# Three rounds of graph message passing with two layer normalisations

A Trainium2 kernel in raw Bass, and a series of changes to it. Each change is traced through the code, then its result is given.

The edges are cut into tiles of 128, and a path of steps, each a tile and a node block, is built first and kept in `path`, `code` and `srcn`. In each of three rounds a loop of `ITERS` passes handles four groups of eight steps: indirect DMAs gather source rows into `msg`, the vector engine builds one-hot tiles in `hot`, the tensor engine multiplies them into `ps`, and the vector engine adds the results into `sums`. A second loop over pairs of node blocks transposes the rows in `cur`, mixes them with the block sums through the weights, and writes `xa` or `xb`. Rounds 0 and 2 end with a normalisation over the features. The engines are ordered only by hand-written semaphores, among them `staged`, `gathered`, `marked`, `summed`, `added`, `rows_in`, `copied`, `mixed` and `block_done`.

## The inputs

The reference program's inputs, by name, type and shape:

~~~text
x: float32 [12500, 64]
src: int32 [400000]
dst: int32 [400000]
edge_attr_64: float32 [400000, 64]
L0_gnn_W_fc: float32 [128, 64]
L0_gnn_b_fc: float32 [64]
L0_gnn_W_res: float32 [64, 64]
L0_gnn_b_res: float32 [64]
L1_gnn_Wm1: float32 [64, 64]
L1_gnn_bm1: float32 [64]
L1_gnn_We1: float32 [64, 64]
L1_gnn_be1: float32 [64]
L1_gnn_Ws1: float32 [64, 64]
L1_gnn_bs1: float32 [64]
L1_gnn_Wm2: float32 [64, 64]
L1_gnn_bm2: float32 [64]
L1_gnn_We2: float32 [64, 64]
L1_gnn_be2: float32 [64]
L1_gnn_Ws2: float32 [64, 64]
L1_gnn_bs2: float32 [64]
~~~

## The kernel

This version passes the check below.

~~~python
from contextlib import ExitStack
import concourse.bass as bass
from concourse import mybir
F32 = mybir.dt.float32
I32 = mybir.dt.int32
ALU = mybir.AluOpType
ACT = mybir.ActivationFunctionType
ENG = mybir.EngineType
AX = mybir.AxisListType
P = 128
EPS = 1e-5
def gnn_program(nc, x, src, dst, edge_attr, W_fc, b_fc, W_res, b_res,
                Wm1, bm1, We1, be1, Ws1, bs1, Wm2, bm2, We2, be2, Ws2, bs2, out):
    N, D = x.shape
    E = src.shape[0]
    TILES = E // P
    BLOCKS = -(-N // P)
    FULL, REST = N // P, N % P
    NPAD = BLOCKS * P
    STEPS = TILES + BLOCKS - 1
    G = 8
    NG = 4
    ITERS = -(-STEPS // (G * NG))
    SG = -(-ITERS * G * NG // P)
    SPAD = SG * P
    TP = 125
    TC = TILES // TP
    FAR = 1.0e6
    assert TILES * P == E and TP * TC == TILES and 0 < REST < P and BLOCKS % 2 == 0
    ctx = ExitStack()
    with ctx:
        def sb(name, shape, dt=F32):
            return ctx.enter_context(nc.sbuf_tensor(name, shape, dt))
        def sem(name):
            return ctx.enter_context(nc.semaphore(name))
        def sems(name, n):
            return [sem(f"{name}{i}") for i in range(n)]
        x_pad = nc.dram_tensor("x_pad", [NPAD, D], F32).ap()
        x1_tab = nc.dram_tensor("x1_tab", [NPAD, D], F32).ap()
        h_tab = nc.dram_tensor("h_tab", [NPAD, D], F32).ap()
        leave_dram = nc.dram_tensor("leave_dram", [TILES], F32).ap()
        path_dram = nc.dram_tensor("path_dram", [2, SPAD], I32).ap()
        sums = sb("sums", [P, NPAD])
        code = sb("code", [P, SPAD])
        srcn = sb("srcn", [P, SPAD])
        msg = sb("msg", [P, NG * G, 2 * D])
        hot = sb("hot", [P, NG * G, P])
        idx = sb("idx", [P, NG * G], I32)
        xa = sb("xa", [P, BLOCKS, D])
        xb = sb("xb", [P, BLOCKS, D])
        ident = sb("ident", [P, P])
        lane = sb("lane", [P, P])
        ones = sb("ones", [P, 1])
        zpad = sb("zpad", [P - REST, D])
        path = sb("path", [1, 2, SPAD], I32)
        deg = sb("deg", [P, BLOCKS])
        rdeg = sb("rdeg", [P, BLOCKS])
        mean = sb("mean", [P, BLOCKS])
        var = sb("var", [P, BLOCKS])
        rstd = sb("rstd", [P, BLOCKS])
        sdev = sb("sdev", [P, BLOCKS])
        epst = sb("epst", [P, 1])
        tile_no = sb("tile_no", [TP, TC])
        leave = sb("leave", [TP, TC])
        blk = sb("blk", [TP, TC], I32)
        step_no = sb("step_no", [P, SG])
        left = sb("left", [P, SG])
        tb = sb("tb", [P, 2, 32])
        tidx = sb("tidx", [P, SG], I32)
        shift = sb("shift", [P, SG])
        past = sb("past", [P, SG])
        tbT = sb("tbT", [64, P], I32)
        wa = sb("wa", [D + 1, 2 * D])
        wbot = sb("wbot", [D, D])
        wme = [sb(f"wme{i}", [2 * D, D]) for i in range(2)]
        ws = [sb(f"ws{i}", [D + 1, D]) for i in range(2)]
        bme = [sb(f"bme{i}", [P, 2, D]) for i in range(2)]
        cur = sb("cur", [P, 2, D])
        curT = sb("curT", [D + 1, 2, P])
        blkT = sb("blkT", [P, 2, P])
        tmp = sb("tmp", [P, 3, D])
        dst_tm = xa[:, :, :].rearrange("p b d -> p (b d)")[0:TP, 0:TC * P].bitcast(I32)
        leave_all = xb[:, :, :].rearrange("p b d -> p (b d)")[:, 0:TILES]
        junk = xb[:, :, :].rearrange("p b d -> p (b d)")[:, TILES:2 * TILES]
        srows = msg[:, :, :].rearrange("p s d -> p (s d)")[:, 0:SPAD].bitcast(I32)
        drows = hot[:, :, :].rearrange("p s d -> p (s d)")[:, 0:SPAD].bitcast(I32)
        srcf = xa[:, :, :].rearrange("p b d -> p (b d)")[:, 0:SPAD]
        relf = sums[:, 0:SPAD]
        ps = ctx.enter_context(nc.psum_tensor("ps", [P, 8, 512], F32))
        s_const = sem("s_const")
        s_dst_in = sem("s_dst_in")
        s_w = sem("s_w")
        s_xpad = sem("s_xpad")
        s_prep = sem("s_prep")
        s_leave = sem("s_leave")
        s_leave_in = sem("s_leave_in")
        s_srows = sem("s_srows")
        s_drows = sem("s_drows")
        s_prT = sem("s_prT")
        s_prC = sem("s_prC")
        s_path = sem("s_path")
        s_path_in = sem("s_path_in")
        s_zero = sem("s_zero")
        staged = [sems(f"staged{r}_", NG) for r in range(3)]
        claimed = [sem(f"claimed{r}") for r in range(3)]
        gathered = [sems(f"gathered{r}_", NG) for r in range(3)]
        ea_in = sems("ea_in", NG)
        marked = [sems(f"marked{r}_", NG) for r in range(3)]
        summed = [sems(f"summed{r}_", NG) for r in range(3)]
        added = [sems(f"added{r}_", NG) for r in range(3)]
        rows_in = [sems(f"rows_in{r}_", 2) for r in range(3)]
        turning = [sem(f"turning{r}") for r in range(3)]
        turned = [sems(f"turned{r}_", 2) for r in range(3)]
        copied = [sems(f"copied{r}_", 2) for r in range(3)]
        mixed = [sems(f"mixed{r}_", 2) for r in range(3)]
        block_done = [sems(f"block_done{r}_", 2) for r in range(3)]
        s_link = [sem(f"s_link{r}") for r in range(3)]
        s_sqrt = sem("s_sqrt")
        s_norm = sem("s_norm")
        s_store = sems("s_store", 3)
        block = ctx.enter_context(nc.Block())
        def group_cols(i, q):
            return bass.ds(i * (G * NG) + q * G, G)
        @block.sync
        def _(sp):
            sp.dma_start(dst_tm, dst.rearrange("(p t e) -> p (t e)", p=TP, e=P)).then_inc(s_dst_in, 16)
            loads = [(wa[0:D, 0:D], W_fc[0:D, :]), (wa[0:D, D:2 * D], W_res),
                     (wa[D:D + 1, 0:D], b_fc.rearrange("(a n) -> a n", a=1)),
                     (wa[D:D + 1, D:2 * D], b_res.rearrange("(a n) -> a n", a=1)),
                     (wbot[:, :], W_fc[D:2 * D, :])]
            for c, (wm, we, s_, bm, be, bs) in enumerate(((Wm1, We1, Ws1, bm1, be1, bs1),
                                                          (Wm2, We2, Ws2, bm2, be2, bs2))):
                loads += [(wme[c][0:D, :], wm), (wme[c][D:2 * D, :], we), (ws[c][0:D, :], s_),
                          (ws[c][D:D + 1, :], bs.rearrange("(a n) -> a n", a=1)),
                          (bme[c][:, 0, :], bm.rearrange("(a n) -> a n", a=1).to_broadcast([P, D])),
                          (bme[c][:, 1, :], be.rearrange("(a n) -> a n", a=1).to_broadcast([P, D]))]
            assert len(loads) == LOADS
            for to, frm in loads:
                sp.dma_start(to, frm).then_inc(s_w, 16)
            sp.dma_start(x_pad[0:N, :], x).then_inc(s_xpad, 16)
            sp.wait_ge(s_const, 1)
            sp.dma_start(x_pad[N:NPAD, :], zpad[:, :]).then_inc(s_xpad, 16)
            sp.wait_ge(s_prep, LEAVE_DONE)
            sp.dma_start(leave_dram.rearrange("(p t) -> p t", p=TP), leave[:, :]).then_inc(s_leave, 16)
            sp.wait_ge(s_leave, 16)
            sp.dma_start(leave_all, leave_dram.rearrange("(a t) -> a t", a=1).to_broadcast([P, TILES]))\
              .then_inc(s_leave_in, 16)
            sp.wait_ge(s_prC, TB_COPIED)
            for j in range(2):
                sp.dma_start(path_dram[j].rearrange("(g p) -> g p", p=P), tbT[32 * j:32 * j + SG, :])\
                  .then_inc(s_path, 16)
            sp.wait_ge(s_path, 32)
            sp.dma_start(path[:, :, :], path_dram.rearrange("(a j) s -> a j s", a=1)).then_inc(s_path_in, 16)
            sp.wait_ge(s_path_in, 16)
            ea = edge_attr.rearrange("(t e) d -> t e d", e=P)
            sp.wait_ge(s_prC, PREP_COPIED)
            with sp.Fori(0, ITERS) as i:
                for q in range(NG):
                    _, tiles = nc.values_load_multi_w_load_instructions(
                        path[0:1, 0, group_cols(i, q)], engines=(ENG.SP,), min_val=0, max_val=TILES - 1,
                        skip_runtime_bounds_check_because="clamped to TILES - 1 when the path was made")
                    sp.wait_ge(summed[0][q], i * 2 + 1)
                    for k in range(G):
                        sp.dma_start(msg[:, q * G + k, D:2 * D],
                                     ea[bass.ds(tiles[k], 1), :, :].rearrange("t e d -> (t e) d"))\
                          .then_inc(ea_in[q], 16)
            for r, table in enumerate((x_pad, x1_tab, h_tab)):
                rows = table.rearrange("(b p) d -> b p d", p=P)
                if r == 0:
                    sp.wait_ge(s_xpad, 32)
                else:
                    sp.wait_ge(s_store[r - 1], 16)
                with sp.Fori(0, BLOCKS // 2) as i:
                    for h in range(2):
                        sp.wait_ge(block_done[r][h], i + 1)
                        sp.dma_start(cur[:, h, :], rows[bass.ds(i * 2 + h, 1), :, :]
                                     .rearrange("b p d -> (b p) d")).then_inc(rows_in[r][h], 16)
                if r == 0:
                    sp.wait_ge(s_norm, NORMED)
                    sp.dma_start(x1_tab.rearrange("(b p) d -> p b d", p=P), xa[:, :, :]).then_inc(s_store[0], 16)
                elif r == 1:
                    for h in range(2):
                        sp.wait_ge(block_done[1][h], BLOCKS // 2 + 1)
                    sp.dma_start(h_tab.rearrange("(b p) d -> p b d", p=P), xb[:, :, :]).then_inc(s_store[1], 16)
                else:
                    sp.wait_ge(s_norm, 2 * NORMED)
                    sp.dma_start(out[0:FULL * P, :].rearrange("(b p) d -> p b d", p=P), xa[:, 0:FULL, :])\
                      .then_inc(s_store[2], 16)
                    sp.dma_start(out[FULL * P:N, :], xa[0:REST, FULL, :]).then_inc(s_store[2], 16)
                    sp.wait_ge(s_store[2], 32)
        @block.gpsimd
        def _(pool):
            pool.memset(zpad[:, :], 0.0).then_inc(s_const, 1)
            pool.memset(ident[:, :], 0.0).then_inc(s_const, 1)
            pool.iota(tile_no[:, :], [[1, TC]], base=0, channel_multiplier=TC,
                      allow_small_or_imprecise_dtypes=True).then_inc(s_const, 1)
            pool.iota(step_no[:, :], [[P, SG]], base=0, channel_multiplier=1,
                      allow_small_or_imprecise_dtypes=True).then_inc(s_const, 1)
            pool.iota(lane[:, :], [[1, P]], base=0, channel_multiplier=0,
                      allow_small_or_imprecise_dtypes=True).then_inc(s_const, 1)
            pool.memset(ones[:, :], 1.0).then_inc(s_const, 1)
            pool.memset(epst[:, :], EPS).then_inc(s_const, 1)
            pool.wait_ge(s_const, 2)
            pool.affine_select(out=ident[:, :], in_=ident[:, :], compare_op=ALU.not_equal, fill=1.0,
                               base=0, pattern=[[-1, P]], channel_multiplier=1).then_inc(s_const, 1)
            pool.wait_ge(s_prep, PATH_DONE)
            for g in range(SG):
                at = bass.IndirectOffsetOnAxis(ap=tidx[:, g:g + 1], axis=0)
                pool.indirect_dma_start(drows[:, g * P:(g + 1) * P], None,
                                        dst.rearrange("(t e) -> t e", e=P), at).then_inc(s_drows, 16)
            for g in range(SG):
                at = bass.IndirectOffsetOnAxis(ap=tidx[:, g:g + 1], axis=0)
                pool.indirect_dma_start(srows[:, g * P:(g + 1) * P], None,
                                        src.rearrange("(t e) -> t e", e=P), at).then_inc(s_srows, 16)
            for r, table in enumerate((x, x1_tab, h_tab)):
                if r == 0:
                    pool.wait_ge(s_prC, PREP_COPIED)
                else:
                    pool.wait_ge(s_store[r - 1], 16)
                with pool.Fori(0, ITERS) as i:
                    for q in range(NG):
                        pool.wait_ge(staged[r][q], i + 1)
                        pool.sem_inc(claimed[r], 1)
                        for k in range(G):
                            s = q * G + k
                            pool.indirect_dma_start(msg[:, s, 0:D], None, table,
                                                    bass.IndirectOffsetOnAxis(ap=idx[:, s:s + 1], axis=0))\
                                .then_inc(gathered[r][q], 16)
        @block.tensor
        def _(pe):
            for free in [*(x for r in range(3) for x in summed[r] + mixed[r])]:
                pe.sem_inc(free, 1)
            pe.wait_ge(s_const, CONSTS)
            pe.wait_ge(s_prep, PATH_DONE)
            pe.transpose(ps[0:64, 7, 0:P], tb[:, :, :].rearrange("p j g -> p (j g)"), ident[:, :])\
              .then_inc(s_prT, 1)
            n = 0
            for which, ready in ((relf, REL_DONE), (srcf, SRC_DONE)):
                pe.wait_ge(s_prep, ready)
                for g0 in range(0, SG, 4):
                    gs = range(g0, min(g0 + 4, SG))
                    if n >= 4:
                        pe.wait_ge(s_prC, 1 + n - 3)
                    for g in gs:
                        last = pe.transpose(ps[:, n % 4, (g - g0) * P:(g - g0 + 1) * P],
                                            which[:, g * P:(g + 1) * P], ident[:, :])
                    last.then_inc(s_prT, 1)
                    n += 1
            pe.wait_ge(s_prC, PREP_COPIED)
            pe.wait_ge(s_w, 16 * LOADS)
            for r in range(3):
                M = 2 * D if r == 0 else D
                with pe.Fori(0, ITERS) as i:
                    for q in range(NG):
                        pe.wait_ge(marked[r][q], i + 1)
                        pe.wait_ge(gathered[r][q], (i + 1) * (16 * G))
                        if r == 0:
                            pe.wait_ge(ea_in[q], (i + 1) * (16 * G))
                        if q >= 2:
                            pe.wait_ge(added[r][q - 2], i * G + (G + 1))
                        else:
                            pe.wait_ge(added[r][q + 2], i * G + 1)
                        for k in range(G):
                            s = q * G + k
                            bank, col = 2 * (q % 2) + k // 4, k % 4
                            if r == 0:
                                nc.tensor.matmul(ps[:, 4 + bank, col:col + 1], hot[:, s, :], ones[:, :],
                                                 start=True, stop=True)
                            last = nc.tensor.matmul(ps[0:M, bank, col * P:(col + 1) * P],
                                                    msg[:, s, 0:M], hot[:, s, :], start=True, stop=True)
                            if k % 4 == 3:
                                last.then_inc(summed[r][q], 1)
                with pe.Fori(0, BLOCKS // 2) as i:
                    for h in range(2):
                        pe.wait_ge(rows_in[r][h], i * 16 + 16)
                        pe.sem_inc(turning[r], 1)
                        pe.transpose(ps[0:D, h, 0:P], cur[:, h, :], ident[:, :]).then_inc(turned[r][h], 1)
                        pe.wait_ge(copied[r][h], i * 2 + 2)
                        pe.wait_ge(block_done[r][h], i + 1)
                        if r == 0:
                            nc.tensor.matmul(ps[:, 2 + h, 0:2 * D], curT[:, h, :], wa[:, :], start=True, stop=True)
                            nc.tensor.matmul(ps[:, 4 + h, 0:D], blkT[0:D, h, :], wbot[:, :],
                                             start=True, stop=True).then_inc(mixed[r][h], 1)
                        else:
                            nc.tensor.matmul(ps[:, 2 + h, 0:D], blkT[:, h, :], wme[r - 1][:, :],
                                             start=True, stop=False)
                            nc.tensor.matmul(ps[:, 2 + h, 0:D], curT[:, h, :], ws[r - 1][:, :],
                                             start=False, stop=True).then_inc(mixed[r][h], 1)
        @block.scalar
        def _(act):
            act.wait_ge(s_prT, 1)
            act.activation(tbT[:, :], ps[0:64, 7, 0:P], ACT.Copy).then_inc(s_prC, 1)
            n = 0
            for which in (code, srcn):
                for g0 in range(0, SG, 4):
                    g1 = min(g0 + 4, SG)
                    act.wait_ge(s_prT, n + 2)
                    act.activation(which[:, g0 * P:g1 * P], ps[:, n % 4, 0:(g1 - g0) * P], ACT.Copy)\
                       .then_inc(s_prC, 1)
                    n += 1
            act.wait_ge(s_prC, PREP_COPIED)
            for r in range(3):
                with act.Fori(0, ITERS) as i:
                    for q in range(NG):
                        act.wait_ge(summed[r][q], i * 2 + 1)
                        nc.scalar.activation(idx[:, q * G:(q + 1) * G], srcn[:, group_cols(i, q)], ACT.Copy)\
                            .then_inc(staged[r][q], 1)
                for q in range(NG):
                    act.wait_ge(added[r][q], ITERS * G + 1)
                with act.Fori(0, BLOCKS // 2) as i:
                    for h in range(2):
                        act.wait_ge(mixed[r][h], i + 1)
                        nc.scalar.activation(blkT[:, h, :], sums[:, bass.ds((i * 2 + h) * P, P)], ACT.Copy)\
                            .then_inc(copied[r][h], 1)
                        act.wait_ge(turned[r][h], i + 1)
                        nc.scalar.activation(curT[0:D, h, :], ps[0:D, h, 0:P], ACT.Copy).then_inc(copied[r][h], 1)
                if r != 1:
                    act.wait_ge(s_norm, (r // 2) * NORMED + 5)
                    nc.scalar.activation(sdev[:, :], var[:, :], ACT.Sqrt, bias=epst[:, :], scale=1.0 / D)\
                        .then_inc(s_sqrt, 1)
        @block.vector
        def _(dve):
            count = [0]
            def prep(ins):
                count[0] += 1
                ins.then_inc(s_prep, 1)
                dve.wait_ge(s_prep, count[0])
            for free in [*(x for r in range(3) for x in added[r] + block_done[r])]:
                dve.sem_inc(free, 1)
            dve.wait_ge(s_dst_in, 16)
            dve.wait_ge(s_const, CONSTS)
            prep(nc.vector.tensor_single_scalar(blk[:, :], dst_tm.rearrange("p (t e) -> p t e", e=P)[:, :, P - 1],
                                                P.bit_length() - 1, op=ALU.arith_shift_right))
            prep(nc.vector.tensor_tensor(leave[:, :], blk[:, :], tile_no[:, :], ALU.add))
            assert count[0] == LEAVE_DONE
            dve.wait_ge(s_leave_in, 16)
            for g in range(SG):
                prep(nc.vector.tensor_scalar(junk, leave_all, step_no[:, g:g + 1], 0.0, ALU.is_lt, ALU.add,
                                             accum_out=left[:, g:g + 1]))
            prep(nc.vector.memset(tb[:, :, :], 0.0))
            prep(nc.vector.tensor_scalar(tb[:, 0, 0:SG], left[:, :], float(TILES - 1), None, ALU.min))
            prep(nc.vector.tensor_copy(tidx[:, :], tb[:, 0, 0:SG]))
            prep(nc.vector.tensor_tensor(tb[:, 1, 0:SG], step_no[:, :], left[:, :], ALU.subtract))
            prep(nc.vector.tensor_scalar(tb[:, 1, 0:SG], tb[:, 1, 0:SG], float(BLOCKS - 1), None, ALU.min))
            prep(nc.vector.tensor_scalar(past[:, :], left[:, :], float(TILES), -FAR, ALU.is_ge, ALU.mult))
            prep(nc.vector.scalar_tensor_tensor(shift[:, :], tb[:, 1, 0:SG], float(P), past[:, :],
                                                ALU.mult, ALU.add))
            assert count[0] == PATH_DONE, count[0]
            dve.wait_ge(s_drows, 16 * SG)
            prep(nc.vector.tensor_tensor(relf.rearrange("p (g e) -> p g e", e=P),
                                         drows.rearrange("p (g e) -> p g e", e=P),
                                         shift[:, :].unsqueeze(2).to_broadcast([P, SG, P]), ALU.subtract))
            assert count[0] == REL_DONE
            dve.wait_ge(s_srows, 16 * SG)
            prep(nc.vector.tensor_copy(srcf, srows))
            assert count[0] == SRC_DONE
            prep(nc.vector.memset(deg[:, :], 0.0))
            prep(nc.vector.memset(curT[D:D + 1, :, :], 1.0))
            dve.wait_ge(s_w, 16 * LOADS)
            for c in range(2):
                prep(nc.vector.tensor_tensor(bme[c][:, 0, :], bme[c][:, 0, :], bme[c][:, 1, :], ALU.add))
            dve.wait_ge(s_path_in, 16)
            dve.wait_ge(s_prC, PREP_COPIED)
            for r in range(3):
                M = 2 * D if r == 0 else D
                nc.vector.memset(sums[0:M, :], 0.0).then_inc(s_zero, 1)
                dve.wait_ge(s_zero, r + 1)
                with dve.Fori(0, ITERS) as i:
                    for q in range(NG):
                        dve.wait_ge(summed[r][q], i * 2 + 1)
                        nc.vector.tensor_tensor(
                            hot[:, q * G:(q + 1) * G, :],
                            code[:, group_cols(i, q)].unsqueeze(2).to_broadcast([P, G, P]),
                            lane[:, :].unsqueeze(1).to_broadcast([P, G, P]), ALU.is_equal)\
                            .then_inc(marked[r][q], 1)
                        _, blocks = nc.values_load_multi_w_load_instructions(
                            path[0:1, 1, group_cols(i, q)], engines=(ENG.DVE,), min_val=0, max_val=BLOCKS - 1,
                            skip_runtime_bounds_check_because="clamped to BLOCKS - 1 when the path was made")
                        for k in range(G):
                            if k % 4 == 0:
                                dve.wait_ge(summed[r][q], i * 2 + (k // 4 + 2))
                            if k:
                                dve.wait_ge(added[r][q], i * G + (k + 1))
                            elif q:
                                dve.wait_ge(added[r][q - 1], i * G + (G + 1))
                            else:
                                dve.wait_ge(added[r][NG - 1], i * G + 1)
                            b = blocks[k]
                            bank, col = 2 * (q % 2) + k // 4, k % 4
                            if r == 0:
                                nc.vector.tensor_tensor(deg[:, bass.ds(b, 1)], deg[:, bass.ds(b, 1)],
                                                        ps[:, 4 + bank, col:col + 1], ALU.add)
                            at = sums[0:M, bass.ds(b * P, P)]
                            nc.vector.tensor_tensor(
                                at, at, ps[0:M, bank, col * P:(col + 1) * P], ALU.add)\
                                .then_inc(added[r][q], 1)
                for q in range(NG):
                    dve.wait_ge(added[r][q], ITERS * G + 1)
                linked = [0]
                if r == 0:
                    nc.vector.tensor_scalar(rdeg[:, :], deg[:, :], 1.0, None, ALU.max).then_inc(s_link[0], 1)
                    dve.wait_ge(s_link[0], 1)
                    nc.vector.reciprocal(rdeg[:, :], rdeg[:, :]).then_inc(s_link[0], 1)
                    dve.wait_ge(s_link[0], 2)
                    linked[0] = 2
                PER = (3, 1, 1)[r]
                base = linked[0]
                with dve.Fori(0, BLOCKS // 2) as i:
                    for h in range(2):
                        b = i * 2 + h
                        dve.wait_ge(mixed[r][h], i + 2)
                        n = [0]
                        def link(ins):
                            n[0] += 1
                            ins.then_inc(s_link[r], 1)
                            dve.wait_ge(s_link[r], i * (2 * PER) + (h * PER + n[0] + base))
                        if r == 0:
                            link(nc.vector.tensor_scalar(tmp[:, 0, :], ps[:, 4 + h, 0:D], rdeg[:, bass.ds(b, 1)],
                                                         None, ALU.mult))
                            link(nc.vector.tensor_tensor(tmp[:, 1, :], tmp[:, 0, :], ps[:, 2 + h, 0:D], ALU.add))
                            link(nc.vector.scalar_tensor_tensor(tmp[:, 2, :], tmp[:, 1, :], 0.0,
                                                                ps[:, 2 + h, D:2 * D], ALU.max, ALU.add))
                            z = xa[:, bass.ds(b, 1), :].rearrange("p b d -> p (b d)")
                            nc.vector.tensor_tensor(z, tmp[:, 2, :], cur[:, h, :], ALU.add)\
                                .then_inc(block_done[r][h], 1)
                        elif r == 1:
                            link(nc.vector.scalar_tensor_tensor(tmp[:, h, :], bme[0][:, 0, :], deg[:, bass.ds(b, 1)],
                                                                ps[:, 2 + h, 0:D], ALU.mult, ALU.add))
                            nc.vector.tensor_scalar(xb[:, bass.ds(b, 1), :].rearrange("p b d -> p (b d)"),
                                                    tmp[:, h, :], 0.0, None, ALU.max).then_inc(block_done[r][h], 1)
                        else:
                            z = xa[:, bass.ds(b, 1), :].rearrange("p b d -> p (b d)")
                            link(nc.vector.scalar_tensor_tensor(tmp[:, h, :], bme[1][:, 0, :], deg[:, bass.ds(b, 1)],
                                                                ps[:, 2 + h, 0:D], ALU.mult, ALU.add))
                            nc.vector.tensor_tensor(z, tmp[:, h, :], z, ALU.add).then_inc(block_done[r][h], 1)
                if r != 1:
                    dve.wait_ge(block_done[r][0], BLOCKS // 2 + 1)
                    dve.wait_ge(block_done[r][1], BLOCKS // 2 + 1)
                    if r == 0:
                        norms = [0]
                    def norm(ins):
                        norms[0] += 1
                        ins.then_inc(s_norm, 1)
                        dve.wait_ge(s_norm, norms[0])
                    norm(nc.vector.tensor_reduce(mean[:, :], xa[:, :, :], AX.X, ALU.add))
                    norm(nc.vector.tensor_scalar(mean[:, :], mean[:, :], 1.0 / D, None, ALU.mult))
                    norm(nc.vector.tensor_tensor(xa[:, :, :], xa[:, :, :],
                                                 mean[:, :].unsqueeze(2).to_broadcast([P, BLOCKS, D]),
                                                 ALU.subtract))
                    norm(nc.vector.tensor_tensor(xb[:, :, :], xa[:, :, :], xa[:, :, :], ALU.mult))
                    norm(nc.vector.tensor_reduce(var[:, :], xb[:, :, :], AX.X, ALU.add))
                    dve.wait_ge(s_sqrt, r // 2 + 1)
                    norm(nc.vector.reciprocal(rstd[:, :], sdev[:, :]))
                    norm(nc.vector.tensor_tensor(xa[:, :, :], xa[:, :, :],
                                                 rstd[:, :].unsqueeze(2).to_broadcast([P, BLOCKS, D]), ALU.mult))
CONSTS = 8
LOADS = 17
STEP_COLS = 26
LEAVE_DONE = 2
PATH_DONE = LEAVE_DONE + STEP_COLS + 7
REL_DONE = PATH_DONE + 1
SRC_DONE = PATH_DONE + 2
TB_COPIED = 1
PREP_COPIED = 1 + 2 * (-(-STEP_COLS // 4))
NORMED = 7
_INS = ['x', 'src', 'dst', 'edge_attr_64', 'L0_gnn_W_fc', 'L0_gnn_b_fc', 'L0_gnn_W_res', 'L0_gnn_b_res',
        'L1_gnn_Wm1', 'L1_gnn_bm1', 'L1_gnn_We1', 'L1_gnn_be1', 'L1_gnn_Ws1', 'L1_gnn_bs1',
        'L1_gnn_Wm2', 'L1_gnn_bm2', 'L1_gnn_We2', 'L1_gnn_be2', 'L1_gnn_Ws2', 'L1_gnn_bs2']
_OUTS = [((12500, 64), 'float32')]
def kernel(**inputs):
    import numpy as _np
    import concourse.bacc as _bacc
    from concourse import mybir as _mybir
    from concourse.bass_utils import run_bass_kernel_spmd as _run
    nc = _bacc.Bacc("TRN2", target_bir_lowering=False, num_devices=1)
    arrays, args = {}, []
    for name in _INS:
        a = _np.ascontiguousarray(inputs[name])
        arrays[f"in_{name}_dram"] = a
        args.append(nc.dram_tensor(f"in_{name}_dram", a.shape, _mybir.dt.from_np(a.dtype), kind="ExternalInput").ap())
    for i, (shape, dtype) in enumerate(_OUTS):
        dt = _mybir.dt.from_np(_np.dtype(dtype))
        args.append(nc.dram_tensor(f"out_{i}_dram", shape, dt, kind="ExternalOutput").ap())
    gnn_program(nc, *args)
    r = _run(nc, [arrays], core_ids=[0])
    return r.results[0]["out_0_dram"]
~~~

## The check

Each version is built for the chip and then run in the instruction-level simulator with its race detector on. The run must end, and the outputs must be finite and agree with the reference within bounds. A version can fail by a data race (a PSUM bank conflict among them), a semaphore race, a deadlock, NaN or inf, wrong values, a read of memory that it has not written, or a refusal by the build. The simulator fills memory that was never written with NaN and refuses most reads of bytes that still belong to an earlier tile.

## Change 1, to the kernel above

~~~diff
--- before.py
+++ after.py
@@ -257,9 +257,9 @@
                         if r == 0:
                             pe.wait_ge(ea_in[q], (i + 1) * (16 * G))
                         if q >= 2:
-                            pe.wait_ge(added[r][q - 2], i * G + (G + 1))
+                            pe.wait_ge(added[r][q - 2], i * G + G)
                         else:
-                            pe.wait_ge(added[r][q + 2], i * G + 1)
+                            pe.wait_ge(added[r][q + 2], i * G)
                         for k in range(G):
                             s = q * G + k
                             bank, col = 2 * (q % 2) + k // 4, k % 4
@@ -276,7 +276,7 @@
                         pe.sem_inc(turning[r], 1)
                         pe.transpose(ps[0:D, h, 0:P], cur[:, h, :], ident[:, :]).then_inc(turned[r][h], 1)
                         pe.wait_ge(copied[r][h], i * 2 + 2)
-                        pe.wait_ge(block_done[r][h], i + 1)
+                        pe.wait_ge(block_done[r][h], i)
                         if r == 0:
                             nc.tensor.matmul(ps[:, 2 + h, 0:2 * D], curT[:, h, :], wa[:, :], start=True, stop=True)
                             nc.tensor.matmul(ps[:, 4 + h, 0:D], blkT[0:D, h, :], wbot[:, :],
~~~

The change lowers by one the counts at which the tensor engine waits on `added` and on `block_done`, while the vector engine still gives each semaphore its initial increment. Two things are to be checked: whether all `G` adds from a bank pair of `ps` have finished before matmuls overwrite it, and whether the vector reads of `ps` for block `h` have finished before the next mixing matmuls write there.

Groups two apart share a bank pair, since `bank` is `2 * (q % 2) + k // 4`. `dve.sem_inc(free, 1)` starts `added` at one, so `i * G + G` passes after seven of eight adds, and `i * G` is one add short too. The same matmuls stand behind `pe.wait_ge(marked[r][q], i + 1)`. The vector engine reaches that `hot` write only past the preceding group's first add. That add waited for every add of the group before it, by `i * G + (G + 1)` on `added[r][q - 1]`, or by `i * G + 1` on `added[r][NG - 1]`. So `marked` already covers all eight adds two groups back.

`block_done` also starts at one, so from `i = 1` on `i` counts only `i - 1` finished blocks. Earlier the tensor engine waits for `rows_in[r][h]` at `i * 16 + 16`, which needs the load of pass `i`. The sync engine issues that load past its own `sp.wait_ge(block_done[r][h], i + 1)`, after `i` finished blocks. Each `block_done` increment follows the `link` waits on the `ps` readers, so those reads are over.

Verdict: it passes the check.

Result: the version passed the check.

## Change 2, on top of change 1

~~~diff
--- before.py
+++ after.py
@@ -118,6 +118,7 @@
         s_sqrt = sem("s_sqrt")
         s_norm = sem("s_norm")
         s_store = sems("s_store", 3)
+        NW = 0
         block = ctx.enter_context(nc.Block())
         def group_cols(i, q):
             return bass.ds(i * (G * NG) + q * G, G)
@@ -159,7 +160,7 @@
                     _, tiles = nc.values_load_multi_w_load_instructions(
                         path[0:1, 0, group_cols(i, q)], engines=(ENG.SP,), min_val=0, max_val=TILES - 1,
                         skip_runtime_bounds_check_because="clamped to TILES - 1 when the path was made")
-                    sp.wait_ge(summed[0][q], i * 2 + 1)
+                    sp.wait_ge(summed[0][q], i * 2)
                     for k in range(G):
                         sp.dma_start(msg[:, q * G + k, D:2 * D],
                                      ea[bass.ds(tiles[k], 1), :, :].rearrange("t e d -> (t e) d"))\
@@ -172,7 +173,7 @@
                     sp.wait_ge(s_store[r - 1], 16)
                 with sp.Fori(0, BLOCKS // 2) as i:
                     for h in range(2):
-                        sp.wait_ge(block_done[r][h], i + 1)
+                        sp.wait_ge(block_done[r][h], i)
                         sp.dma_start(cur[:, h, :], rows[bass.ds(i * 2 + h, 1), :, :]
                                      .rearrange("b p d -> (b p) d")).then_inc(rows_in[r][h], 16)
                 if r == 0:
@@ -180,7 +181,7 @@
                     sp.dma_start(x1_tab.rearrange("(b p) d -> p b d", p=P), xa[:, :, :]).then_inc(s_store[0], 16)
                 elif r == 1:
                     for h in range(2):
-                        sp.wait_ge(block_done[1][h], BLOCKS // 2 + 1)
+                        sp.wait_ge(block_done[1][h], BLOCKS // 2)
                     sp.dma_start(h_tab.rearrange("(b p) d -> p b d", p=P), xb[:, :, :]).then_inc(s_store[1], 16)
                 else:
                     sp.wait_ge(s_norm, 2 * NORMED)
@@ -228,8 +229,6 @@
                                 .then_inc(gathered[r][q], 16)
         @block.tensor
         def _(pe):
-            for free in [*(x for r in range(3) for x in summed[r] + mixed[r])]:
-                pe.sem_inc(free, 1)
             pe.wait_ge(s_const, CONSTS)
             pe.wait_ge(s_prep, PATH_DONE)
             pe.transpose(ps[0:64, 7, 0:P], tb[:, :, :].rearrange("p j g -> p (j g)"), ident[:, :])\
@@ -302,14 +301,15 @@
             for r in range(3):
                 with act.Fori(0, ITERS) as i:
                     for q in range(NG):
-                        act.wait_ge(summed[r][q], i * 2 + 1)
+                        act.wait_ge(gathered[r][q], i * (16 * G))
+                        act.wait_ge(summed[r][q], i * 2)
                         nc.scalar.activation(idx[:, q * G:(q + 1) * G], srcn[:, group_cols(i, q)], ACT.Copy)\
                             .then_inc(staged[r][q], 1)
                 for q in range(NG):
-                    act.wait_ge(added[r][q], ITERS * G + 1)
+                    act.wait_ge(added[r][q], ITERS * G)
                 with act.Fori(0, BLOCKS // 2) as i:
                     for h in range(2):
-                        act.wait_ge(mixed[r][h], i + 1)
+                        act.wait_ge(mixed[r][h], i)
                         nc.scalar.activation(blkT[:, h, :], sums[:, bass.ds((i * 2 + h) * P, P)], ACT.Copy)\
                             .then_inc(copied[r][h], 1)
                         act.wait_ge(turned[r][h], i + 1)
@@ -325,8 +325,6 @@
                 count[0] += 1
                 ins.then_inc(s_prep, 1)
                 dve.wait_ge(s_prep, count[0])
-            for free in [*(x for r in range(3) for x in added[r] + block_done[r])]:
-                dve.sem_inc(free, 1)
             dve.wait_ge(s_dst_in, 16)
             dve.wait_ge(s_const, CONSTS)
             prep(nc.vector.tensor_single_scalar(blk[:, :], dst_tm.rearrange("p (t e) -> p t e", e=P)[:, :, P - 1],
@@ -367,7 +365,7 @@
                 dve.wait_ge(s_zero, r + 1)
                 with dve.Fori(0, ITERS) as i:
                     for q in range(NG):
-                        dve.wait_ge(summed[r][q], i * 2 + 1)
+                        dve.wait_ge(summed[r][q], i * 2)
                         nc.vector.tensor_tensor(
                             hot[:, q * G:(q + 1) * G, :],
                             code[:, group_cols(i, q)].unsqueeze(2).to_broadcast([P, G, P]),
@@ -378,13 +376,13 @@
                             skip_runtime_bounds_check_because="clamped to BLOCKS - 1 when the path was made")
                         for k in range(G):
                             if k % 4 == 0:
-                                dve.wait_ge(summed[r][q], i * 2 + (k // 4 + 2))
+                                dve.wait_ge(summed[r][q], i * 2 + (k // 4 + 1))
                             if k:
-                                dve.wait_ge(added[r][q], i * G + (k + 1))
+                                dve.wait_ge(added[r][q], i * G + k)
                             elif q:
-                                dve.wait_ge(added[r][q - 1], i * G + (G + 1))
+                                dve.wait_ge(added[r][q - 1], i * G + G)
                             else:
-                                dve.wait_ge(added[r][NG - 1], i * G + 1)
+                                dve.wait_ge(added[r][NG - 1], i * G)
                             b = blocks[k]
                             bank, col = 2 * (q % 2) + k // 4, k % 4
                             if r == 0:
@@ -395,7 +393,7 @@
                                 at, at, ps[0:M, bank, col * P:(col + 1) * P], ALU.add)\
                                 .then_inc(added[r][q], 1)
                 for q in range(NG):
-                    dve.wait_ge(added[r][q], ITERS * G + 1)
+                    dve.wait_ge(added[r][q], ITERS * G)
                 linked = [0]
                 if r == 0:
                     nc.vector.tensor_scalar(rdeg[:, :], deg[:, :], 1.0, None, ALU.max).then_inc(s_link[0], 1)
@@ -408,7 +406,7 @@
                 with dve.Fori(0, BLOCKS // 2) as i:
                     for h in range(2):
                         b = i * 2 + h
-                        dve.wait_ge(mixed[r][h], i + 2)
+                        dve.wait_ge(mixed[r][h], i + 1)
                         n = [0]
                         def link(ins):
                             n[0] += 1
@@ -434,8 +432,8 @@
                                                                 ps[:, 2 + h, 0:D], ALU.mult, ALU.add))
                             nc.vector.tensor_tensor(z, tmp[:, h, :], z, ALU.add).then_inc(block_done[r][h], 1)
                 if r != 1:
-                    dve.wait_ge(block_done[r][0], BLOCKS // 2 + 1)
-                    dve.wait_ge(block_done[r][1], BLOCKS // 2 + 1)
+                    dve.wait_ge(block_done[r][0], BLOCKS // 2)
+                    dve.wait_ge(block_done[r][1], BLOCKS // 2)
                     if r == 0:
                         norms = [0]
                     def norm(ins):
~~~

The change removes the initial increments of `summed`, `mixed`, `added` and `block_done`, lowers waits on them by one, adds a scalar wait on `gathered` before `idx`, and defines `NW`. Two things are to be checked: whether every wait on those four semaphores names the count its producers reach from zero, and whether the `gathered` count is reachable from groups already `staged`.

With `G = 8`, the tensor engine raises `summed` at `k` 3 and 7, so `2 * i` stands before pass `i`; the waits ask `i * 2` there and `k // 4 + 1` more for each half. `added` gains eight per pass: add `k` asks `i * G + k`, the next group asks `i * G + G`, pass starts ask `i * G`, and the end asks `ITERS * G`. `mixed` and `block_done` gain one per half and pass: `mixed` is asked at `i` and `i + 1`, `block_done` at `i` and finally at `BLOCKS // 2`, which is 49. At `i = 0` a wait that frees a buffer asks zero where nothing in that round's loop has used the buffer yet; the tensor engine's `i * G + G` for `q >= 2` asks for the eight adds of group `q - 2`, whose matmuls it has already issued. So each count is reached from zero.

`gathered[r][q]` gains eight DMAs of 16, or 128, per pass. In pass `i` the scalar engine asks `i * (16 * G)`, the total of passes 0 to `i - 1`. GpSimd issues those DMAs after `staged[r][q]` reaches at most `i`, which the scalar engine supplied in its earlier passes. No increment behind this wait is needed, so it is satisfied.

Verdict: it passes the check.

Result: the version passed the check.

## Change 3, on top of change 2

~~~diff
--- before.py
+++ after.py
@@ -365,7 +365,7 @@
                 dve.wait_ge(s_zero, r + 1)
                 with dve.Fori(0, ITERS) as i:
                     for q in range(NG):
-                        dve.wait_ge(summed[r][q], i * 2)
+                        dve.wait_ge(summed[r][q], i * G)
                         nc.vector.tensor_tensor(
                             hot[:, q * G:(q + 1) * G, :],
                             code[:, group_cols(i, q)].unsqueeze(2).to_broadcast([P, G, P]),
~~~

The change makes the vector engine wait for `summed[r][q]` to reach `i * G`, in place of `i * 2`, before it writes `hot`. Two things are to be checked: whether the tensor engine's increments bring `summed[r][q]` to `i * G` without needing the `marked` increment behind that wait, and whether the matmuls of the previous iteration have finished reading `hot` when it is rewritten.

In a group's eight steps `last.then_inc(summed[r][q], 1)` runs at `k` 3 and 7, so `summed[r][q]` gains two per pass. The new wait asks `i * G`, eight per pass. At `i = 0` it asks zero: `hot` is written for four groups, `marked[0][q]` becomes 1, the matmuls and adds of that pass finish, and `summed[0][0]` stands at 2.

At `i = 1`, `q = 0`, the vector engine asks `summed[0][0]` for 8. The tensor engine would raise it, but in its second pass it first needs `marked[0][0]` at 2. It holds 1, and the missing increment belongs to the `hot` write behind the vector wait. The circle is closed. The scalar and sync engines run one pass further and stop at `i = 2`, asking `summed[0][0]` for 4; GpSimd then stops for `staged[0][0]` at 3.

For the second place, `2 * i` already counts every earlier matmul of the group, so a count of `8 * i` could not release `hot` early. From `i = 1` on it is never reached, and all five engines stay parked.

Verdict: it deadlocks.

Result: the version deadlocked.

~~~text
DeadlockException: Deadlock detected!
simulate(): machine quiescent with 5 timeline(s) still parked — deadlock:
  Core 0: PE waits for DVE, DVE waits for PE.
  The program has branches, so an instruction said to be still to come may never run.
  Core 0: PE is stuck at I-1022 (RegisterAlu, just before kernel.py:266): marked0_0 (Sem145) is 1 and must be >= 2. DVE I-1704 (TensorTensor, kernel.py:369) adds 1 on each pass of its loop, and DVE is stuck in that loop at I-3408.
  Core 0: DVE is stuck at I-3408 (FusedRegOps, just before kernel.py:369): summed0_0 (Sem157) is 2 and must be >= 8. PE I-1035 (Matmult, kernel.py:268) adds 1 on each pass of its loop, and PE is stuck in that loop at I-1022; 1 more instruction would add to it.
[cut]
~~~
